# A change to a kernel

A Trainium2 kernel in raw Bass. Each change is traced through the code before it is run; then its result is given, and at the end why.

## The inputs

From the reference program:

~~~python
kernel_name = 'mk_hybrid_d1_jaxref_r8_e373a1'
~~~

The reference program's inputs, by name, type and shape:

~~~text
L0_attn_a_x: float32 [2, 1024, 128]
L0_attn_a_W_q: float32 [128, 1024]
L0_attn_a_W_k: float32 [128, 1024]
L0_attn_a_W_v: float32 [128, 1024]
L0_attn_a_content_bias: float32 [16, 64]
L0_attn_a_relative_bias: float32 [16, 64]
L0_attn_a_W_rel: float32 [64, 64]
L0_attn_a_b_rel: float32 [64]
L0_attn_a_W_o: float32 [1024, 128]
L0_attn_a_b_o: float32 [128]
L0_attn_b_w_qkv: float32 [128, 384]
L0_attn_b_b_qkv: float32 [384]
L0_attn_b_w_out: float32 [128, 128]
L0_attn_b_b_out: float32 [128]
L0_ffn_W_r: float32 [128, 128]
L0_ffn_W_k: float32 [128, 128]
L0_ffn_W_v: float32 [128, 128]
L0_ffn_mu_r: float32 [128]
L0_ffn_mu_k: float32 [128]
~~~

## The kernel

This version passes the check below. Parts that the changes do not touch are left out, as marked.

~~~python
from contextlib import ExitStack
import numpy as np
import concourse.bass as bass
from concourse import mybir
P = 128
E = 128
NB, NT = 2, 1024
BLK = NT // P
H, D = 16, 64
NP_ = H // 2
CH = 512
CB = CH // P
HALO = 16
SUB = 32
WIN = SUB + 2 * HALO
NW = CH // SUB
CK = CH + 2 * HALO
KH = CK // 2
SIDE = WIN
EDGE = HALO + SIDE
XC = CK + 2 * SIDE
NX = NW + 2
HB, DB = 16, 8
PARTS = 3
KROWS = PARTS * PARTS * DB
EPS = 1e-5
INF = 10000.0
SCALE = 1.0 / float(np.sqrt(np.float32(H * D)))
ALU = mybir.AluOpType
ACT = mybir.ActivationFunctionType
AX = mybir.AxisListType
# ... lines 32 to 34 left out
    inv = (1.0 / np.float32(10000.0) ** (np.arange(0, D, 2, dtype=np.float32) / np.float32(D))).astype(np.float64)
# ... lines 36 to 42 left out
        for blk in range(CB):
# ... lines 44 to 58 left out
def layouts(i):
# ... lines 60 to 63 left out
    w_out = a["L0_attn_b_w_out"].reshape(HB // 2, 2, 1, DB, E)
    w_out = np.broadcast_to(w_out, (HB // 2, 2, DB, DB, E)).reshape(HB // 2, P, E).transpose(1, 0, 2)
    return {
# ... lines 67 to 73 left out
        "brel": np.tile(a["L0_attn_a_b_rel"], 2)[:, None],
# ... lines 75 to 78 left out
        "wout": w_out, "bout": a["L0_attn_b_b_out"][None, :],
    }
def program(nc, ins, out_dram, split_dram, rq_dram):
    ctx = ExitStack()
    with ctx:
        def sb(name, shape, dt=F32):
            return ctx.enter_context(nc.sbuf_tensor(name, shape, dt))
        def sem(name):
            return ctx.enter_context(nc.semaphore(name))
        ps = ctx.enter_context(nc.psum_tensor("ps", [P, 8, 512], F32))
# ... lines 89 to 97 left out
        bo = sb("bo_sb", [1, E])
        bout = sb("bout_sb", [1, E])
# ... lines 100 to 105 left out
        wout = sb("wout_sb", [P, NP_, E])
# ... lines 107 to 116 left out
        ones = sb("ones", [1, P])
        mu_rest = sb("mu_rest", [P, 2])
        wvo = sb("wvo", [P, H, E])
# ... lines 120 to 129 left out
        arena = sb("arena", [P, 16384])
        zh = arena[:, 0:8192].rearrange("p (h t) -> p h t", h=H)
# ... lines 132 to 139 left out
        g_all = arena[:, 0:8192].rearrange("p (g t) -> p g t", g=NP_)
        r_buf = arena[:, 8192:16384].rearrange("p (g t) -> p g t", g=8)
# ... lines 142 to 146 left out
        xh = sb("xh", [P, CB, E])
# ... lines 148 to 155 left out
        x_mid = x_tok
        x_out = x1
# ... lines 158 to 163 left out
        rk = sb("rk", [P, NB * BLK, E])
        v_tok = sb("v_tok", [P, NB * BLK, E])
        parts = sb("parts", [P, 2, PARTS, CH], BF16)
        qs = wu[:].rearrange("p a g s d -> p (a g s d)").bitcast(BF16).rearrange("p (b h t) -> p b h t", b=2, h=2)
        ks = wvo[:].rearrange("p h e -> p (h e)").bitcast(BF16).rearrange("p (b h t) -> p b h t", b=2, h=2)
        rqx = qt[:].rearrange("p b h t -> p b (h t)")
        wf = xw[:].rearrange("p w e -> p (w e)")[:, 0:2 * 2 * BLK * DB * DB].rearrange("p (s h k a d) -> p s h k a d", s=2, h=2, k=BLK, a=DB)
        lbuf = kt[:].rearrange("p b h t -> p (b h t)")[:, 0:2 * NT].rearrange("p (b t) -> p b t", b=2)
# ... lines 172 to 179 left out
        ln = {k: {n: sem(f"{k}_{n}") for n in ("st", "mv", "lnv", "rstd", "xh", "t_ps", "t_ev")} for k in "fb"}
        names = "f_prev f_mix f_r_ps f_k_ps f_relu f_sq f_exp f_one f_sig f_v_ps f_gate f_out".split()
        f_prev, f_mix, f_r_ps, f_k_ps, f_relu, f_sq, f_exp, f_one, f_sig, f_v_ps, f_gate, f_out = map(sem, names)
# ... lines 183 to 186 left out
        names = "wf_done den_act den_dve ln_done r_act r_dve r_free o_ps x3_done out_stored".split()
        (wf_done, den_act, den_dve, ln_done, r_act, r_dve, r_free, o_ps, x3_done, out_stored) = map(sem, names)
        stack_in, rqx_in, z_done, g_done = ([sem(f"{n}{s}") for s in range(2)] for n in ("stack_in", "rqx_in", "z_done", "g_done"))
# ... lines 190 to 194 left out
        W_ALL = 16 * len(loads)
        def zh_view(v, par):
            return zh[:, par::2, 2 * v * SUB:(2 * v + 2) * SUB].rearrange("p g (w t) -> p w g t", w=2)
# ... lines 198 to 219 left out
        def ffn_pe(t, n):
            t.wait_ge(ln["f"]["xh"], n + 1)
            t.wait_ge(f_exp, n + START)
            for blk in range(CB):
                mm = t.transpose(ps[:, 5, blk * P:(blk + 1) * P], xh[:, blk, :], ident[:])
            mm.then_inc(ln["f"]["t_ps"], 1)
            t.wait_ge(f_mix, n * 2 + 2)
            t.wait_ge(f_relu, n + START)
            t.matmul(ps[:, 6, :], wk_t[:], fmix[:, 1, :], start=True, stop=True).then_inc(f_k_ps, 1)
            t.wait_ge(ln["f"]["t_ev"], n + 1)
            for blk in range(CB):
                mm = t.matmul(ps[:, 5, blk * P:(blk + 1) * P], fmix[:, 0, blk * P:(blk + 1) * P], wr_t[:], start=True, stop=True)
            mm.then_inc(f_r_ps, 1)
            t.wait_ge(f_sq, n + 1)
            t.wait_ge(f_gate, n + START)
            for blk in range(CB):
                mm = t.matmul(ps[:, 7, blk * P:(blk + 1) * P], fk2[:, blk * P:(blk + 1) * P], wv2_t[:], start=True, stop=True)
            mm.then_inc(f_v_ps, 1)
        def ffn_act(a, n, b, hf):
            ln_act(a, n, "f")
            a.wait_ge(ln["f"]["t_ps"], n + 1)
            a.copy(fx[:, bass.ds(b, 1), bass.ds(hf * CH + 1, CH)].rearrange("p a t -> p (a t)"), ps[:, 5, :]).then_inc(ln["f"]["t_ev"], 1)
            a.wait_ge(f_k_ps, n + 1)
            a.activation(fk[:], ps[:, 6, :], ACT.Relu).then_inc(f_relu, 1)
            a.wait_ge(f_relu, n + 1 + START)
            a.wait_ge(f_v_ps, n + START)
            a.activation(fk2[:], fk[:], ACT.Square).then_inc(f_sq, 1)
            a.wait_ge(f_r_ps, n + 1)
            a.activation(fe[:], ps[:, 5, :], ACT.Exp, scale=-1.0).then_inc(f_exp, 1)
        def ffn_dve(d, n, b, hf, src, res, dst):
            ln_dve(d, n, "f", src)
            d.wait_ge(ln["f"]["t_ev"], n + 1)
            cur = fx[:, bass.ds(b, 1), bass.ds(hf * CH + 1, CH)].rearrange("p a t -> p (a t)")
            prev = fx[:, bass.ds(b, 1), bass.ds(hf * CH, CH)].rearrange("p a t -> p (a t)")
            for k in (1, 0):
                d.tensor_scalar(fprev[:, k, :], prev, mu_rest[:, k:k + 1], None, ALU.mult).then_inc(f_prev, 1)
            for m, k in enumerate((1, 0)):
                d.wait_ge(f_prev, n * 2 + m + 1)
                d.scalar_tensor_tensor(fmix[:, k, :], cur, mu[:, k:k + 1], fprev[:, k, :], ALU.mult, ALU.add).then_inc(f_mix, 1)
            d.wait_ge(f_exp, n + 1 + START)
            d.tensor_scalar(fs[:], fe[:], 1.0, None, ALU.add).then_inc(f_one, 1)
            d.wait_ge(f_one, n + 1)
            d.reciprocal(fo[:], fs[:]).then_inc(f_sig, 1)
            d.wait_ge(f_sig, n + 1)
            d.wait_ge(f_v_ps, n + 1 + START)
            d.tensor_tensor(fs[:], ps[:, 7, :], fo[:], ALU.mult).then_inc(f_gate, 1)
            d.wait_ge(f_gate, n + 1 + START)
            d.tensor_tensor(dst, fs[:].rearrange("p (k e) -> p k e", e=E), res, ALU.add).then_inc(f_out, 1)
        START, START_DMA = 1, 16
        first = {
            "sp": (parts_stored, rq_stored, out_stored),
            "pool": (rot_done, norm_done, b_rot),
            "pe": (s_ps, pt_ps, pv_ps, y_ps, k_ps, f_v_ps, o_ps, z_done[0], z_done[1]),
            "act": (q_ev, k_ev, pt_ev, b_rqt, b_hi, f_exp, f_relu, exp_done, ln_done, r_act),
            "dve": (u_ev, x1_done, s_masked, b_qkv, b_r1, b_lo, x3_done, f_gate, r_dve, g_done[0], g_done[1]),
        }
        def start(eng, name):
            for s in first[name]:
                eng.sem_inc(s, START_DMA if name == "sp" else START)
        block = ctx.enter_context(nc.Block())
        @block.sync
        def _(sp):
            start(sp, "sp")
            sp.dma_start(x_tok[:], ins["x"]).then_inc(x_loaded, 16)
            for dst, name in loads:
                src = ins[name]
                sp.dma_start(dst[:] if not isinstance(dst, bass.AP) else dst, src).then_inc(w_loaded, 16)
            for buf in range(2):
                sp.dma_start(kt[D:P, buf, 0, :], ins["enc_k"]).then_inc(enc_loaded, 16)
                sp.dma_start(kt[0:D, buf, 1, :], ins["enc_k"]).then_inc(enc_loaded, 16)
            with sp.Fori(0, NB) as b:
                with sp.Fori(0, NT // CH) as hf:
                    c = b * 2 + hf
                    sp.wait_ge(b_lo, c * 2 + 2 + START)
                    for w in range(2):
                        sp.dma_start(split_dram[w, bass.ds(b, 1), :, :, bass.ds(hf * CH, CH)].rearrange("a s p t -> p (a s) t"),
                                     parts[:, w]).then_inc(parts_stored, 16)
                    sp.wait_ge(b_rqt, c + 1 + START)
                    sp.dma_start(rq_dram[bass.ds(b, 1), :, bass.ds(hf * CH, CH)].rearrange("a p t -> p (a t)"),
                                 rqt[:]).then_inc(rq_stored, 16)
            sp.wait_ge(parts_stored, 2 * 16 * NB * (NT // CH) + START_DMA)
            sp.wait_ge(rq_stored, 16 * NB * (NT // CH) + START_DMA)
            with sp.Fori(0, NB) as b:
                with sp.Fori(0, NP_ // 2) as pp:
                    for s in range(2):
                        sp.wait_ge(z_done[s], b * (NP_ // 2) + pp + START)
                        sp.wait_ge(g_done[s], b * (NP_ // 2) + pp + START)
                        for h in range(2):
                            row = (pp * 4 + (2 * s + h)) * DB
                            for side, dst in ((0, qs), (1, ks)):
                                src = split_dram[side, bass.ds(b, 1), :, bass.ds(row, DB), :].rearrange("a s p t -> (a s) p t")
                                if side == 0:
                                    src = src.unsqueeze(1).broadcast_to([PARTS, PARTS, DB, NT])
                                else:
                                    src = src.unsqueeze(0).broadcast_to([PARTS, PARTS, DB, NT])
                                for part in range(PARTS):
                                    sp.dma_start(dst[part * PARTS * DB:(part + 1) * PARTS * DB, s, h, :],
                                                 src[part]).then_inc(stack_in[s], 16)
                        src = rq_dram[bass.ds(b, 1), bass.ds(pp * 32 + 16 * s, 16), :].rearrange("a p t -> (a p) t")
                        sp.dma_start(rqx[:, s, :], src.unsqueeze(1).broadcast_to([16, DB, NT])).then_inc(rqx_in[s], 16)
                with sp.Fori(0, NT // CH) as hf:
                    n = b * 2 + hf
                    sp.wait_ge(f_out, n + 5)
                    sp.dma_start(out_dram[bass.ds(n, 1)].rearrange("a p k e -> p (a k) e"), x_out[:]).then_inc(out_stored, 16)
            sp.wait_ge(out_stored, 16 * NB * (NT // CH) + START_DMA)
        @block.gpsimd
        def _(pool):
# ... lines 327 to 391 left out
            with g.Fori(0, NB) as b:
                with g.Fori(0, NP_ // 2) as pp:
                    for s in range(2):
                        g.wait_ge(z_done[s], b * (NP_ // 2) + pp + START)
                        for h in range(2):
                            at = bass.ds((pp * 4 + (2 * s + h)) * DB, DB)
                            keys = bass.ds(b * BLK, BLK)
                            ins_ = g.tensor_tensor(wf[:, s, h], rk[:, keys, at].unsqueeze(3).broadcast_to([P, BLK, DB, DB]),
                                                   v_tok[:, keys, at].unsqueeze(2).broadcast_to([P, BLK, DB, DB]), ALU.mult)
                        ins_.then_inc(wf_done, 1)
        @block.tensor
        def _(pe):
# ... lines 404 to 439 left out
            with t.Fori(0, NB) as b:
                with t.Fori(0, NT // CH) as hf:
# ... lines 442 to 468 left out
                    def turn_probs(p):
                        t.wait_ge(norm_done, c * NP_ + p + 1 + START)
                        t.wait_ge(pt_ev, c * NP_ + p + START)
                        for blk in range(CB):
                            mm = t.transpose(ps[:, 7, blk * P:(blk + 1) * P], pr[:, p % 2, blk].rearrange("p h w -> p (h w)"), ident[:])
                        mm.then_inc(pt_ps, 1)
                    t.wait_ge(xc_ready, c + 1)
# ... lines 476 to 486 left out
                    for p in range(NP_):
                        if p + 1 < NP_:
                            proj(p + 1)
                        if p >= 1:
                            turn_probs(p - 1)
                        scores(p)
                    turn_probs(NP_ - 1)
# ... lines 494 to 507 left out
                    for blk in range(CB):
                        t.wait_ge(ze_ev, c * 8 + 2 * blk + 2)
                        t.wait_ge(zo_ev, c * 8 + 2 * blk + 2)
                        dst = ps[:, 4, blk * P:(blk + 1) * P]
                        for h in range(H):
                            t.matmul(dst, zh[:, h, blk * P:(blk + 1) * P], wvo[:, h, :], start=(h == 0), stop=False)
                        mm = t.matmul(dst, ones[:], bo[:], start=False, stop=True)
                    mm.then_inc(y_ps, 1)
# ... lines 516 to 537 left out
            with t.Fori(0, NB) as b:
                with t.Fori(0, NP_ // 2) as pp:
                    for s in range(2):
                        it = b * NP_ + pp * 2 + s
                        def den(gi, k):
                            h, jb = gi % 2, gi // 2
                            for ih in range(2):
                                mm = t.matmul(ps[:, k + ih, :], ks[0:KROWS, s, h, jb * P:(jb + 1) * P],
                                              qs[0:KROWS, s, h, ih * 512:(ih + 1) * 512], start=True, stop=True)
                            return mm
                        def den_a(n):
                            gi = 4 * (n // 3) + n % 3
                            if n >= 2:
                                t.wait_ge(ln_done, it * 12 + n - 1 + START)
                            else:
                                t.wait_ge(ln_done, it * 12 + START)
                            den(gi, 2 * (n % 2)).then_inc(den_act, 1)
                        def den_d(m):
                            t.wait_ge(r_dve, it * 4 + m + START)
                            den(4 * m + 3, 4).then_inc(den_dve, 1)
                        def z(jb):
                            m = jb // 2
                            t.wait_ge(r_act, it * 12 + 3 * m + (2 if jb % 2 == 0 else 3) + START)
                            if jb % 2:
                                t.wait_ge(r_dve, it * 4 + m + 1 + START)
                            for ih in range(2):
                                for h in range(2):
                                    mm = t.matmul(ps[D * h:D * (h + 1), 6 + ih, :], wf[:, s, h, jb].rearrange("p a d -> p (a d)"),
                                                  r_buf[:, 4 * (m % 2) + 2 * (jb % 2) + h, ih * 512:(ih + 1) * 512],
                                                  start=(jb == 0), stop=(jb == BLK - 1))
                            return mm
                        t.wait_ge(x3_done, b + START)
                        t.wait_ge(f_gate, b * 2 + 4 + START)
                        t.wait_ge(stack_in[s], (b * (NP_ // 2) + pp) * 192 + 192)
                        for m in range(4):
                            den_d(m)
                            den_a(3 * m)
                            if m:
                                z(2 * m - 2)
                            den_a(3 * m + 1)
                            den_a(3 * m + 2)
                            if m:
                                z(2 * m - 1).then_inc(r_free, 1)
                            else:
                                t.wait_ge(wf_done, it + 1)
                                t.wait_ge(g_done[1 - s], b * (NP_ // 2) + pp + s + START)
                        z(6)
                        z(7).then_inc(z_done[s], 1)
                t.wait_ge(g_done[1], (b + 1) * (NP_ // 2) + START)
                t.wait_ge(ln_done, b * 96 + 96 + START)
                for blk in range(BLK):
                    dst = ps[:, blk // CB, (blk % CB) * P:(blk % CB + 1) * P]
                    for p in range(NP_):
                        t.matmul(dst, g_all[:, p, blk * P:(blk + 1) * P], wout[:, p, :], start=(p == 0), stop=False)
                    mm = t.matmul(dst, ones[:], bout[:], start=False, stop=True)
                mm.then_inc(o_ps, 1)
                with t.Fori(0, NT // CH) as hf:
                    ffn_pe(t, b * 2 + hf + 4)
        @block.scalar
        def _(act):
# ... lines 598 to 617 left out
            with a.Fori(0, NB) as b:
                with a.Fori(0, NT // CH) as hf:
                    c = b * 2 + hf
                    def evac_proj(p):
                        a.wait_ge(q_ps, c * NP_ + p + 1)
                        a.wait_ge(s_ps, c * NP_ + max(p - 1, 0) + START)
                        a.activation(qt[0:D, p % 2, 0, :], ps[0:D, 0, :], ACT.Identity, bias=cb_pair[0:D, p:p + 1])
                        a.activation(qt[D:P, p % 2, 1, :], ps[D:P, 0, :], ACT.Identity, bias=cb_pair[D:P, p:p + 1]).then_inc(q_ev, 1)
                        a.wait_ge(k_ps, c * NP_ + p + 1 + START)
                        for par in range(2):
                            rows = slice(D * par, D * par + D)
                            ins_ = a.activation(kt[rows, p % 2, par, :].rearrange("p (a t) -> p a t", a=2), ps[rows, 3:5, 0:KH],
                                                ACT.Identity, bias=brel[rows, 0:1])
                        ins_.then_inc(k_ev, 1)
                    def exp_s(p):
                        a.wait_ge(sub_done, c * NP_ + p + 1)
                        a.wait_ge(pt_ps, c * NP_ + max(p - 1, 0) + START)
                        a.activation(pr[:, p % 2], sm[:, p % 2], ACT.Exp, scale=SCALE).then_inc(exp_done, 1)
                    def evac_probs(p):
                        a.wait_ge(pt_ps, c * NP_ + p + 1 + START)
                        if p == 0:
                            a.wait_ge(rq_stored, c * 16 + START_DMA)
                            a.wait_ge(b_rot, c + START)
                            a.wait_ge(b_lo, c * 2 + START)
                        a.copy(pt[:, p, :], ps[:, 7, :]).then_inc(pt_ev, 1)
# ... lines 643 to 648 left out
                    for p in range(NP_ + 1):
# ... lines 650 to 653 left out
                        if p >= 1:
                            evac_probs(p - 1)
# ... lines 656 to 675 left out
            with a.Fori(0, NB) as b:
                with a.Fori(0, NP_ // 2) as pp:
                    for s in range(2):
                        it = b * NP_ + pp * 2 + s
                        def log(n):
                            a.wait_ge(den_act, it * 12 + n + 1)
                            if n >= 2:
                                a.wait_ge(r_act, it * 12 + n - 1 + START)
                            else:
                                a.wait_ge(r_act, it * 12 + START)
                            a.activation(lbuf[:, n % 2, :], ps[:, 2 * (n % 2):2 * (n % 2) + 2, :].rearrange("p a t -> p (a t)"),
                                         ACT.Ln).then_inc(ln_done, 1)
                        def inv(n):
                            m = n // 3
                            a.wait_ge(ln_done, it * 12 + n + 1 + START)
                            if m >= 2:
                                a.wait_ge(r_free, it * 3 + m - 1)
                            else:
                                a.wait_ge(z_done[1 - s], b * (NP_ // 2) + pp + s + START)
                            a.activation(r_buf[:, 4 * (m % 2) + n % 3, :], lbuf[:, n % 2, :], ACT.Exp, scale=-1.0).then_inc(r_act, 1)
                        log(0)
                        for n in range(12):
                            if n + 1 < 12:
                                log(n + 1)
                            inv(n)
# ... lines 701 to 703 left out
        def _(dve):
# ... lines 705 to 737 left out
            with d.Fori(0, NB) as b:
                with d.Fori(0, NT // CH) as hf:
# ... lines 740 to 783 left out
                    d.wait_ge(b_qkv_ps, c + 1)
# ... lines 785 to 799 left out
            with d.Fori(0, NB) as b:
                with d.Fori(0, NP_ // 2) as pp:
                    for s in range(2):
                        it = b * NP_ + pp * 2 + s
                        for m in range(4):
                            d.wait_ge(den_dve, it * 4 + m + 1)
                            if m >= 2:
                                d.wait_ge(r_free, it * 3 + m - 1)
                            else:
                                d.wait_ge(z_done[1 - s], b * (NP_ // 2) + pp + s + START)
                            d.reciprocal(r_buf[:, 4 * (m % 2) + 3, :], ps[:, 4:6, :].rearrange("p a t -> p (a t)")).then_inc(r_dve, 1)
                        d.wait_ge(z_done[s], b * (NP_ // 2) + pp + 1 + START)
                        d.wait_ge(rqx_in[s], (b * (NP_ // 2) + pp) * 16 + 16)
                        d.wait_ge(o_ps, b + START)
                        d.tensor_tensor(g_all[:, bass.ds(pp * 2 + s, 1), :].rearrange("p a t -> p (a t)"),
                                        ps[:, 6:8, :].rearrange("p a t -> p (a t)"), rqx[:, s, :], ALU.mult).then_inc(g_done[s], 1)
                d.wait_ge(o_ps, b + 1 + START)
                x_b = x_mid[:, bass.ds(b * BLK, BLK), :]
                d.tensor_tensor(x_b, ps[:, 0:2, :].rearrange("p a (k e) -> p (a k) e", e=E), x_b, ALU.add).then_inc(x3_done, 1)
                with d.Fori(0, NT // CH) as hf:
                    n = b * 2 + hf
                    d.wait_ge(x3_done, b + 1 + START)
# ... lines 822 to 824 left out
def kernel(**inputs):
# ... lines 826 to 831 left out
    ins = {k: nc.dram_tensor(f"in_{k}", v.shape, mybir.dt.from_np(v.dtype), kind="ExternalInput").ap() for k, v in arrays.items()}
    out = nc.dram_tensor("out", [NB * NT // CH, P, CB, E], F32, kind="ExternalOutput").ap()
    split = nc.dram_tensor("split_parts", [2, NB, PARTS, P, NT], BF16, kind="Internal").ap()
    rq = nc.dram_tensor("rotated_q", [NB, P, NT], F32, kind="Internal").ap()
# ... lines 836 to 840 left out
~~~

## The check

Each version is built for the chip and then run in the instruction-level simulator with its race detector on. The run must end, and the outputs must be finite and agree with the reference within bounds. A version can fail by a data race, a semaphore race, a deadlock, NaN or inf, wrong values, a read of memory that it has not written, or a refusal by the build. The simulator fills memory that was never written with NaN and refuses most reads of bytes that still belong to an earlier tile.

## Change 1, to the kernel above

~~~diff
--- before.py
+++ after.py
@@ -76,7 +76,7 @@
         "wr_t": a["L0_ffn_W_r"].T, "wk_t": a["L0_ffn_W_k"].T, "wv2_t": a["L0_ffn_W_v"].T,
         "mu": np.stack([a["L0_ffn_mu_r"], a["L0_ffn_mu_k"]], 1),
         "wqkv": a["L0_attn_b_w_qkv"], "bqkv": np.broadcast_to(a["L0_attn_b_b_qkv"], (P, 3 * HB * DB)),
-        "wout": w_out, "bout": a["L0_attn_b_b_out"][None, :],
+        "wout": w_out, "bout": np.broadcast_to(a["L0_attn_b_b_out"], (P, E)),
     }
 def program(nc, ins, out_dram, split_dram, rq_dram):
     ctx = ExitStack()
@@ -96,7 +96,7 @@
         rb_t = sb("rb_t_sb", [D, H])
         brel = sb("brel_sb", [P, 1])
         bo = sb("bo_sb", [1, E])
-        bout = sb("bout_sb", [1, E])
+        bout = sb("bout_sb", [P, E])
         wr_t = sb("wr_t_sb", [P, E])
         wk_t = sb("wk_t_sb", [P, E])
         wv2_t = sb("wv2_t_sb", [P, E])
@@ -137,7 +137,9 @@
         wv_t = arena[0:D, 2048:4096].rearrange("p (h e) -> p h e", h=H)
         wo = arena[0:D, 4096:6144].rearrange("p (h e) -> p h e", h=H)
         xn = arena[:, 6144:8192].rearrange("p (k e) -> p k e", e=E)
-        g_all = arena[:, 0:8192].rearrange("p (g t) -> p g t", g=NP_)
+        z_sb = arena[:, 0:2048].rearrange("p (s t) -> p s t", s=2)
+        g_sb = arena[:, 2048:4096].rearrange("p (s t) -> p s t", s=2)
+        half_ln = arena[:, 4096:4608]
         r_buf = arena[:, 8192:16384].rearrange("p (g t) -> p g t", g=8)
         stat = sb("stat", [P, NB * BLK, 6])
         mv = sb("mv", [P, NB * BLK, 2])
@@ -184,9 +186,10 @@
                  "parts_stored rq_stored").split()
         (b_qkv_ps, b_qkv, b_min, b_exp, b_elu, b_t1, b_t2, b_rot, b_qk_t, b_rq_t, b_hi, b_r1, b_mid, b_lo, b_rqt,
          parts_stored, rq_stored) = map(sem, names)
-        names = "wf_done den_act den_dve ln_done r_act r_dve r_free o_ps x3_done out_stored".split()
-        (wf_done, den_act, den_dve, ln_done, r_act, r_dve, r_free, o_ps, x3_done, out_stored) = map(sem, names)
-        stack_in, rqx_in, z_done, g_done = ([sem(f"{n}{s}") for s in range(2)] for n in ("stack_in", "rqx_in", "z_done", "g_done"))
+        names = "wf_done den_act ln_done r_act r_free item_ps item_done b_bias out_stored".split()
+        (wf_done, den_act, ln_done, r_act, r_free, item_ps, item_done, b_bias, out_stored) = map(sem, names)
+        stack_in, rqx_in, z_done, z_ev, g_done = ([sem(f"{n}{s}") for s in range(2)]
+                                                  for n in ("stack_in", "rqx_in", "z_done", "z_ev", "g_done"))
         loads = [(ident, "ident"), (wq, "wq"), (wk, "wk"), (wq_t, "wq_t"), (wv_t, "wv_t"), (wo, "wo"), (rel, "rel"),
                  (cb_pair, "cb_pair"), (cb_t, "cb_t"), (rb_t, "rb_t"), (brel, "brel"), (bo, "bo"), (bout, "bout"),
                  (wr_t, "wr_t"), (wk_t, "wk_t"), (wv2_t, "wv2_t"), (mu, "mu"), (wqkv, "wqkv"), (bqkv, "bqkv"),
@@ -266,16 +269,43 @@
             d.wait_ge(f_gate, n + 1 + START)
             d.tensor_tensor(dst, fs[:].rearrange("p (k e) -> p k e", e=E), res, ALU.add).then_inc(f_out, 1)
         START, START_DMA = 1, 16
+        RF = 2
         first = {
             "sp": (parts_stored, rq_stored, out_stored),
-            "pool": (rot_done, norm_done, b_rot),
-            "pe": (s_ps, pt_ps, pv_ps, y_ps, k_ps, f_v_ps, o_ps, z_done[0], z_done[1]),
-            "act": (q_ev, k_ev, pt_ev, b_rqt, b_hi, f_exp, f_relu, exp_done, ln_done, r_act),
-            "dve": (u_ev, x1_done, s_masked, b_qkv, b_r1, b_lo, x3_done, f_gate, r_dve, g_done[0], g_done[1]),
+            "pool": (rot_done, norm_done, b_rot, g_done[0], g_done[1]),
+            "pe": (s_ps, pt_ps, pv_ps, y_ps, k_ps, f_v_ps, z_done[0], z_done[1]),
+            "act": (q_ev, k_ev, pt_ev, b_rqt, b_hi, f_exp, f_relu, exp_done),
+            "dve": (u_ev, x1_done, s_masked, b_qkv, b_r1, b_lo, f_gate),
         }
         def start(eng, name):
             for s in first[name]:
                 eng.sem_inc(s, START_DMA if name == "sp" else START)
+            if name == "pe":
+                eng.sem_inc(r_free, RF)
+        NI = NB * NP_ // 2
+        ACT_LIST = [0, 1, 2, 4, 5, 6, 8, 9, 10, 12, 13, 15, 14]
+        NA = len(ACT_LIST)
+        ITEMS = [("U", 0), ("U", 1), ("U", 2), ("U", 3), ("O", 0), ("U", 4), ("U", 5), ("O", 1), ("U", 6)]
+        PER = len(ITEMS)
+        def turn_no(i, s):
+            return 2 * i + s
+        def items_of(it):
+            if isinstance(it, int) and it == 0:
+                return [x for x in ITEMS if x[0] == "U"], 0
+            return ITEMS, it * PER - 2
+        def before(i, s):
+            return (i, 0) if s else (i - 1, 1)
+        def if_any(eng, s, n):
+            if not isinstance(n, int) or n > 0:
+                eng.wait_ge(s, n)
+        def turns(eng, body):
+            for s in range(2):
+                body(0, s)
+            with eng.Fori(1, NI - 1) as i:
+                for s in range(2):
+                    body(i, s)
+            for s in range(2):
+                body(NI - 1, s)
         block = ctx.enter_context(nc.Block())
         @block.sync
         def _(sp):
@@ -299,28 +329,24 @@
                                  rqt[:]).then_inc(rq_stored, 16)
             sp.wait_ge(parts_stored, 2 * 16 * NB * (NT // CH) + START_DMA)
             sp.wait_ge(rq_stored, 16 * NB * (NT // CH) + START_DMA)
-            with sp.Fori(0, NB) as b:
-                with sp.Fori(0, NP_ // 2) as pp:
-                    for s in range(2):
-                        sp.wait_ge(z_done[s], b * (NP_ // 2) + pp + START)
-                        sp.wait_ge(g_done[s], b * (NP_ // 2) + pp + START)
-                        for h in range(2):
-                            row = (pp * 4 + (2 * s + h)) * DB
-                            for side, dst in ((0, qs), (1, ks)):
-                                src = split_dram[side, bass.ds(b, 1), :, bass.ds(row, DB), :].rearrange("a s p t -> (a s) p t")
-                                if side == 0:
-                                    src = src.unsqueeze(1).broadcast_to([PARTS, PARTS, DB, NT])
-                                else:
-                                    src = src.unsqueeze(0).broadcast_to([PARTS, PARTS, DB, NT])
-                                for part in range(PARTS):
-                                    sp.dma_start(dst[part * PARTS * DB:(part + 1) * PARTS * DB, s, h, :],
-                                                 src[part]).then_inc(stack_in[s], 16)
-                        src = rq_dram[bass.ds(b, 1), bass.ds(pp * 32 + 16 * s, 16), :].rearrange("a p t -> (a p) t")
-                        sp.dma_start(rqx[:, s, :], src.unsqueeze(1).broadcast_to([16, DB, NT])).then_inc(rqx_in[s], 16)
-                with sp.Fori(0, NT // CH) as hf:
-                    n = b * 2 + hf
-                    sp.wait_ge(f_out, n + 5)
-                    sp.dma_start(out_dram[bass.ds(n, 1)].rearrange("a p k e -> p (a k) e"), x_out[:]).then_inc(out_stored, 16)
+            with sp.Fori(0, NI) as i:
+                for s in range(2):
+                    it = turn_no(i, s)
+                    sp.wait_ge(z_done[s], i + START)
+                    for h in range(2):
+                        b, row = it // NP_, ((it % NP_) * 2 + h) * DB
+                        for side, dst in ((0, qs), (1, ks)):
+                            src = split_dram[side, bass.ds(b, 1), :, bass.ds(row, DB), :].rearrange("a s p t -> (a s) p t")
+                            src = src.unsqueeze(1 - side).broadcast_to([PARTS, PARTS, DB, NT])
+                            for part in range(PARTS):
+                                sp.dma_start(dst[part * PARTS * DB:(part + 1) * PARTS * DB, s, h, :],
+                                             src[part]).then_inc(stack_in[s], 16)
+                    sp.wait_ge(g_done[s], i + START)
+                    src = rq_dram[bass.ds(it // NP_, 1), bass.ds((it % NP_) * 16, 16), :].rearrange("a p t -> (a p) t")
+                    sp.dma_start(rqx[:, s, :], src.unsqueeze(1).broadcast_to([16, DB, NT])).then_inc(rqx_in[s], 16)
+            with sp.Fori(0, NB * NT // CH) as n:
+                sp.wait_ge(f_out, n + 5)
+                sp.dma_start(out_dram[bass.ds(n, 1)].rearrange("a p k e -> p (a k) e"), x_out[:]).then_inc(out_stored, 16)
             sp.wait_ge(out_stored, 16 * NB * (NT // CH) + START_DMA)
         @block.gpsimd
         def _(pool):
@@ -389,16 +415,26 @@
                                     t1[:, :, HB:], t2[:, :, HB:], ALU.add).then_inc(b_rot, 1)
             g.wait_ge(b_rot, NB * (NT // CH) + START)
             g.wait_ge(b_qkv, NB * (NT // CH) + START)
-            with g.Fori(0, NB) as b:
-                with g.Fori(0, NP_ // 2) as pp:
-                    for s in range(2):
-                        g.wait_ge(z_done[s], b * (NP_ // 2) + pp + START)
-                        for h in range(2):
-                            at = bass.ds((pp * 4 + (2 * s + h)) * DB, DB)
-                            keys = bass.ds(b * BLK, BLK)
-                            ins_ = g.tensor_tensor(wf[:, s, h], rk[:, keys, at].unsqueeze(3).broadcast_to([P, BLK, DB, DB]),
-                                                   v_tok[:, keys, at].unsqueeze(2).broadcast_to([P, BLK, DB, DB]), ALU.mult)
-                        ins_.then_inc(wf_done, 1)
+            def features(i, s):
+                b, p = turn_no(i, s) // NP_, turn_no(i, s) % NP_
+                for h in range(2):
+                    at, keys = bass.ds((2 * p + h) * DB, DB), bass.ds(b * BLK, BLK)
+                    ins_ = g.tensor_tensor(wf[:, s, h], rk[:, keys, at].unsqueeze(3).broadcast_to([P, BLK, DB, DB]),
+                                           v_tok[:, keys, at].unsqueeze(2).broadcast_to([P, BLK, DB, DB]), ALU.mult)
+                ins_.then_inc(wf_done, 1)
+            def gather(i, s):
+                it = turn_no(i, s)
+                g.wait_ge(z_ev[s], i + 1)
+                g.wait_ge(rqx_in[s], (i + 1) * 16)
+                if not isinstance(i, int) or i > 0:
+                    g.wait_ge(item_ps, it * PER - 2 - PER + 8)
+                g.tensor_tensor(g_sb[:, s, :], z_sb[:, s, :], rqx[:, s, :], ALU.mult).then_inc(g_done[s], 1)
+                if not isinstance(i, int) or i < NI - 1:
+                    g.wait_ge(z_done[s], i + 1 + START)
+                    features(i + 1, s)
+            features(0, 0)
+            features(0, 1)
+            turns(g, gather)
         @block.tensor
         def _(pe):
             t = nc.tensor
@@ -472,6 +508,15 @@
                         for blk in range(CB):
                             mm = t.transpose(ps[:, 7, blk * P:(blk + 1) * P], pr[:, p % 2, blk].rearrange("p h w -> p (h w)"), ident[:])
                         mm.then_inc(pt_ps, 1)
+                    def values_out(blk):
+                        t.wait_ge(ze_ev, c * 8 + 2 * blk + 2)
+                        t.wait_ge(zo_ev, c * 8 + 2 * blk + 2)
+                        dst = ps[:, 4, blk * P:(blk + 1) * P]
+                        for h in range(H):
+                            t.matmul(dst, zh[:, h, blk * P:(blk + 1) * P], wvo[:, h, :], start=(h == 0), stop=False)
+                        mm = t.matmul(dst, ones[:], bo[:], start=False, stop=True)
+                        if blk == CB - 1:
+                            mm.then_inc(y_ps, 1)
                     t.wait_ge(xc_ready, c + 1)
                     t.wait_ge(b_qkv, c + START)
                     t.wait_ge(x1_done, c + START)
@@ -487,9 +532,10 @@
                     for p in range(NP_):
                         if p + 1 < NP_:
                             proj(p + 1)
-                        if p >= 1:
-                            turn_probs(p - 1)
+                        if p >= 2:
+                            turn_probs(p - 2)
                         scores(p)
+                    turn_probs(NP_ - 2)
                     turn_probs(NP_ - 1)
                     t.wait_ge(pt_ev, c * NP_ + NP_ + START)
                     t.wait_ge(q_ev, c * NP_ + NP_ + START)
@@ -505,14 +551,9 @@
                                 mm = t.matmul(ps[:, 2 * (v % 2) + par, w2 * 256:(w2 + 1) * 256].rearrange("p (g t) -> p g t", g=NP_),
                                               xw[rows, w + 2 * (1 - par), :], pt[rows, :, w * SUB:(w + 1) * SUB], start=True, stop=True)
                             mm.then_inc(pv_ps, 1)
-                    for blk in range(CB):
-                        t.wait_ge(ze_ev, c * 8 + 2 * blk + 2)
-                        t.wait_ge(zo_ev, c * 8 + 2 * blk + 2)
-                        dst = ps[:, 4, blk * P:(blk + 1) * P]
-                        for h in range(H):
-                            t.matmul(dst, zh[:, h, blk * P:(blk + 1) * P], wvo[:, h, :], start=(h == 0), stop=False)
-                        mm = t.matmul(dst, ones[:], bo[:], start=False, stop=True)
-                    mm.then_inc(y_ps, 1)
+                        if v % 2 and v > 1:
+                            values_out(v // 2 - 1)
+                    values_out(CB - 1)
                     ffn_pe(t, c)
                     t.wait_ge(ln["b"]["xh"], c + 1)
                     t.wait_ge(ln["f"]["t_ev"], c + 1)
@@ -535,64 +576,97 @@
                     mm.then_inc(b_rq_t, 1)
             t.wait_ge(b_rqt, 4 + START)
             t.wait_ge(b_r1, 8 + START)
-            with t.Fori(0, NB) as b:
-                with t.Fori(0, NP_ // 2) as pp:
-                    for s in range(2):
-                        it = b * NP_ + pp * 2 + s
-                        def den(gi, k):
-                            h, jb = gi % 2, gi // 2
-                            for ih in range(2):
-                                mm = t.matmul(ps[:, k + ih, :], ks[0:KROWS, s, h, jb * P:(jb + 1) * P],
-                                              qs[0:KROWS, s, h, ih * 512:(ih + 1) * 512], start=True, stop=True)
-                            return mm
-                        def den_a(n):
-                            gi = 4 * (n // 3) + n % 3
-                            if n >= 2:
-                                t.wait_ge(ln_done, it * 12 + n - 1 + START)
-                            else:
-                                t.wait_ge(ln_done, it * 12 + START)
-                            den(gi, 2 * (n % 2)).then_inc(den_act, 1)
-                        def den_d(m):
-                            t.wait_ge(r_dve, it * 4 + m + START)
-                            den(4 * m + 3, 4).then_inc(den_dve, 1)
-                        def z(jb):
-                            m = jb // 2
-                            t.wait_ge(r_act, it * 12 + 3 * m + (2 if jb % 2 == 0 else 3) + START)
-                            if jb % 2:
-                                t.wait_ge(r_dve, it * 4 + m + 1 + START)
-                            for ih in range(2):
-                                for h in range(2):
-                                    mm = t.matmul(ps[D * h:D * (h + 1), 6 + ih, :], wf[:, s, h, jb].rearrange("p a d -> p (a d)"),
-                                                  r_buf[:, 4 * (m % 2) + 2 * (jb % 2) + h, ih * 512:(ih + 1) * 512],
-                                                  start=(jb == 0), stop=(jb == BLK - 1))
-                            return mm
-                        t.wait_ge(x3_done, b + START)
-                        t.wait_ge(f_gate, b * 2 + 4 + START)
-                        t.wait_ge(stack_in[s], (b * (NP_ // 2) + pp) * 192 + 192)
-                        for m in range(4):
-                            den_d(m)
-                            den_a(3 * m)
-                            if m:
-                                z(2 * m - 2)
-                            den_a(3 * m + 1)
-                            den_a(3 * m + 2)
-                            if m:
-                                z(2 * m - 1).then_inc(r_free, 1)
-                            else:
-                                t.wait_ge(wf_done, it + 1)
-                                t.wait_ge(g_done[1 - s], b * (NP_ // 2) + pp + s + START)
-                        z(6)
-                        z(7).then_inc(z_done[s], 1)
-                t.wait_ge(g_done[1], (b + 1) * (NP_ // 2) + START)
-                t.wait_ge(ln_done, b * 96 + 96 + START)
-                for blk in range(BLK):
-                    dst = ps[:, blk // CB, (blk % CB) * P:(blk % CB + 1) * P]
-                    for p in range(NP_):
-                        t.matmul(dst, g_all[:, p, blk * P:(blk + 1) * P], wout[:, p, :], start=(p == 0), stop=False)
-                    mm = t.matmul(dst, ones[:], bout[:], start=False, stop=True)
-                mm.then_inc(o_ps, 1)
-                with t.Fori(0, NT // CH) as hf:
-                    ffn_pe(t, b * 2 + hf + 4)
+            def den(s, gi, ih, bank):
+                h, jb = gi % 2, gi // 2
+                return t.matmul(ps[:, bank, :], ks[0:KROWS, s, h, jb * P:(jb + 1) * P],
+                                qs[0:KROWS, s, h, ih * 512:(ih + 1) * 512], start=True, stop=True)
+            def den_a(i, s, n):
+                no = turn_no(i, s) * NA + n
+                bank = 2 * ((s * NA + n) % 2)
+                if_any(t, ln_done, no - 1)
+                gi = ACT_LIST[n]
+                if gi == 15:
+                    mm = den(s, gi, 1, bank)
+                else:
+                    den(s, gi, 0, bank)
+                    mm = den(s, gi, 1, bank + 1)
+                mm.then_inc(den_act, 1)
+            def item(i, s, k):
+                items, base = items_of(turn_no(i, s))
+                kind, j = items[k]
+                bank = 4 + (s + k) % 2
+                if_any(t, item_done, base + k - 1)
+                if kind == "U":
+                    mm = den(s, 4 * (j // 2) + 3, j % 2, bank)
+                else:
+                    pi, ps_ = before(i, s)
+                    t.wait_ge(g_done[ps_], pi + 1 + START)
+                    p = turn_no(pi, ps_) % NP_
+                    for blk in range(CB):
+                        at = (j * CB + blk) * P
+                        mm = t.matmul(ps[:, bank, blk * P:(blk + 1) * P], g_sb[:, ps_, at:at + P],
+                                      wout[:, bass.ds(p, 1), :].rearrange("p a e -> p (a e)"), start=True, stop=True)
+                mm.then_inc(item_ps, 1)
+            def items(i, s, names):
+                lst, _ = items_of(turn_no(i, s))
+                for x in names:
+                    if x in lst:
+                        item(i, s, lst.index(x))
+            def z(i, s, jb):
+                it, m = turn_no(i, s), jb // 2
+                t.wait_ge(r_act, it * NA + 3 * m + (2 if jb % 2 == 0 else 3 if m < 3 else 4))
+                if jb % 2:
+                    lst, base = items_of(it)
+                    t.wait_ge(item_done, base + lst.index(("U", min(2 * m + 1, 6))) + 1)
+                for ih in range(2):
+                    for h in range(2):
+                        mm = t.matmul(ps[D * h:D * (h + 1), 6 + ih, :], wf[:, s, h, jb].rearrange("p a d -> p (a d)"),
+                                      r_buf[:, 4 * (m % 2) + 2 * (jb % 2) + h, ih * 512:(ih + 1) * 512],
+                                      start=(jb == 0), stop=(jb == BLK - 1))
+                return mm
+            def turn_pe(i, s):
+                it = turn_no(i, s)
+                for m in range(4):
+                    if m < 3:
+                        ni, ns, nm = i, s, m + 1
+                    else:
+                        (ni, ns), nm = ((i, 1) if s == 0 else (i + 1, 0)), 0
+                    more = m < 3 or s == 0 or not isinstance(i, int) or i < NI - 1
+                    new = [n for n in range(NA) if ACT_LIST[n] // 4 == nm] if more else []
+                    halves = [("U", j) for j in (2 * nm, 2 * nm + 1) if j < 7] if more else []
+                    if m == 1:
+                        halves = [("O", 0)] + halves
+                    if m == 2:
+                        halves = [("O", 1)] + halves
+                    if more and nm == 0:
+                        t.wait_ge(stack_in[ns], (ni + 1) * 192)
+                    items(ni, ns, halves[:1])
+                    for n in new[:1]:
+                        den_a(ni, ns, n)
+                    if m == 0:
+                        t.wait_ge(wf_done, it + 1)
+                        pi, ps_ = before(i, s)
+                        if_any(t, z_ev[ps_], pi + 1)
+                    z(i, s, 2 * m)
+                    items(ni, ns, halves[1:2])
+                    for n in new[1:3]:
+                        den_a(ni, ns, n)
+                    items(ni, ns, halves[2:])
+                    mm = z(i, s, 2 * m + 1)
+                    for n in new[3:]:
+                        den_a(ni, ns, n)
+                    mm.then_inc(r_free, 1)
+            t.wait_ge(stack_in[0], 192)
+            items(0, 0, [("U", 0)])
+            den_a(0, 0, 0)
+            den_a(0, 0, 1)
+            items(0, 0, [("U", 1)])
+            den_a(0, 0, 2)
+            turns(t, turn_pe)
+            for j in range(2):
+                item(NI, 0, j)
+            with t.Fori(0, NB * NT // CH) as n:
+                ffn_pe(t, n + 4)
         @block.scalar
         def _(act):
             a = nc.scalar
@@ -651,8 +725,9 @@
                             exp_s(p - 1)
                         if p + 1 < NP_:
                             evac_proj(p + 1)
-                        if p >= 1:
-                            evac_probs(p - 1)
+                        if p >= 2:
+                            evac_probs(p - 2)
+                    evac_probs(NP_ - 1)
                     for v in range(NW // 2):
                         a.wait_ge(pv_ps, c * 16 + 2 * v + 1 + START)
                         a.wait_ge(y_ps, c + START)
@@ -673,31 +748,43 @@
                     a.wait_ge(b_rq_t, c + 1)
                     a.wait_ge(rq_stored, c * 16 + START_DMA)
                     a.copy(rqt[:], ps[:, 5, :]).then_inc(b_rqt, 1)
+            def parts_of(s, n):
+                k = (s * NA + n) % 2
+                gi = ACT_LIST[n]
+                r = r_buf[:, gi % 8, :]
+                if gi == 15:
+                    return ps[:, 2 * k, :], lbuf[:, k, 0:512], r[:, 512:1024]
+                return ps[:, 2 * k:2 * k + 2, :].rearrange("p a t -> p (a t)"), lbuf[:, k, :], r
+            def log(i, s, n):
+                no = turn_no(i, s) * NA + n
+                src, buf, _ = parts_of(s, n)
+                a.wait_ge(den_act, no + 1)
+                if_any(a, r_act, no - 1)
+                a.activation(buf, src, ACT.Ln).then_inc(ln_done, 1)
+            def inv(i, s, n):
+                it, no = turn_no(i, s), turn_no(i, s) * NA + n
+                _, buf, dst = parts_of(s, n)
+                a.wait_ge(ln_done, no + 1)
+                a.wait_ge(r_free, it * 4 + ACT_LIST[n] // 4 - 1 + RF)
+                a.activation(dst, buf, ACT.Exp, scale=-1.0).then_inc(r_act, 1)
+            def copy_sums(i, s):
+                a.wait_ge(z_done[s], i + 1 + START)
+                a.wait_ge(g_done[s], i + START)
+                a.copy(z_sb[:, s, :], ps[:, 6:8, :].rearrange("p a t -> p (a t)")).then_inc(z_ev[s], 1)
+            def turn_act(i, s):
+                last = isinstance(i, int) and i == NI - 1 and s == 1
+                for n in range(NA):
+                    if n + 1 < NA:
+                        log(i, s, n + 1)
+                    elif not last:
+                        log(*((i, 1) if s == 0 else (i + 1, 0)), 0)
+                    inv(i, s, n)
+                    if n == 0 and not (isinstance(i, int) and i == 0 and s == 0):
+                        copy_sums(*before(i, s))
+            log(0, 0, 0)
+            turns(a, turn_act)
+            copy_sums(NI - 1, 1)
             with a.Fori(0, NB) as b:
-                with a.Fori(0, NP_ // 2) as pp:
-                    for s in range(2):
-                        it = b * NP_ + pp * 2 + s
-                        def log(n):
-                            a.wait_ge(den_act, it * 12 + n + 1)
-                            if n >= 2:
-                                a.wait_ge(r_act, it * 12 + n - 1 + START)
-                            else:
-                                a.wait_ge(r_act, it * 12 + START)
-                            a.activation(lbuf[:, n % 2, :], ps[:, 2 * (n % 2):2 * (n % 2) + 2, :].rearrange("p a t -> p (a t)"),
-                                         ACT.Ln).then_inc(ln_done, 1)
-                        def inv(n):
-                            m = n // 3
-                            a.wait_ge(ln_done, it * 12 + n + 1 + START)
-                            if m >= 2:
-                                a.wait_ge(r_free, it * 3 + m - 1)
-                            else:
-                                a.wait_ge(z_done[1 - s], b * (NP_ // 2) + pp + s + START)
-                            a.activation(r_buf[:, 4 * (m % 2) + n % 3, :], lbuf[:, n % 2, :], ACT.Exp, scale=-1.0).then_inc(r_act, 1)
-                        log(0)
-                        for n in range(12):
-                            if n + 1 < 12:
-                                log(n + 1)
-                            inv(n)
                 with a.Fori(0, NT // CH) as hf:
                     ffn_act(a, b * 2 + hf + 4, b, hf)
         @block.vector
@@ -781,6 +868,9 @@
                     ffn_dve(d, c, b, hf, lambda k: x1[:, k, :], x1[:], x_mid[:, bass.ds(c * CB, CB), :])
                     d.wait_ge(f_out, c + 1)
                     ln_dve(d, c, "b", lambda k: x_mid[:, bass.ds(c * CB + k, 1), :].rearrange("p a e -> p (a e)"))
+                    d.wait_ge(ln["b"]["xh"], c + 1)
+                    x_c = x_mid[:, bass.ds(c * CB, CB), :]
+                    d.tensor_tensor(x_c, x_c, bout[:].unsqueeze(1).broadcast_to([P, CB, E]), ALU.add).then_inc(b_bias, 1)
                     d.wait_ge(b_qkv_ps, c + 1)
                     bias = lambda lo, hi: bqkv[:, lo:hi].unsqueeze(1).broadcast_to([P, CB, hi - lo])
                     d.tensor_tensor(qkv[:], ps[:, 0:CB, 0:2 * E], bias(0, 2 * E), ALU.add)
@@ -797,28 +887,38 @@
                         d.wait_ge(b_mid, c * 2 + side + 1)
                         d.wait_ge(b_r1, c * 2 + side + 1 + START)
                         d.tensor_tensor(parts[:, side, 2, :], rest[:, side, :], parts[:, side, 1, :], ALU.subtract).then_inc(b_lo, 1)
+            def take(i, s, k):
+                it = turn_no(i, s)
+                lst, base = items_of(it)
+                kind, j = lst[k]
+                bank = 4 + (s + k) % 2
+                if kind == "U":
+                    m = j // 2
+                    d.wait_ge(r_free, it * 4 + m - 1 + RF)
+                    d.wait_ge(item_ps, base + k + 1)
+                    d.reciprocal(r_buf[:, (4 * m + 3) % 8, (j % 2) * 512:(j % 2 + 1) * 512], ps[:, bank, :]).then_inc(item_done, 1)
+                else:
+                    b = turn_no(*before(i, s)) // NP_
+                    at = x_mid[:, bass.ds(b * BLK + j * CB, CB), :]
+                    d.wait_ge(item_ps, base + k + 1)
+                    if_any(d, item_done, base + k + 1 - PER + (1 if isinstance(it, int) and it <= 1 else 0))
+                    d.tensor_tensor(at, ps[:, bank, :].rearrange("p (k e) -> p k e", e=E), at, ALU.add).then_inc(item_done, 1)
+            def turn_dve(i, s):
+                for k in range(len(items_of(turn_no(i, s))[0])):
+                    take(i, s, k)
+            d.wait_ge(b_bias, NB * (NT // CH))
+            turns(d, turn_dve)
+            total = NB * NP_ * PER - 2
+            for j in range(2):
+                b = NB - 1
+                at = x_mid[:, b * BLK + j * CB:b * BLK + (j + 1) * CB, :]
+                d.wait_ge(item_ps, total + j + 1)
+                d.wait_ge(item_done, total)
+                d.tensor_tensor(at, ps[:, 4 + j, :].rearrange("p (k e) -> p k e", e=E), at, ALU.add).then_inc(item_done, 1)
+            d.wait_ge(item_done, total + 2)
             with d.Fori(0, NB) as b:
-                with d.Fori(0, NP_ // 2) as pp:
-                    for s in range(2):
-                        it = b * NP_ + pp * 2 + s
-                        for m in range(4):
-                            d.wait_ge(den_dve, it * 4 + m + 1)
-                            if m >= 2:
-                                d.wait_ge(r_free, it * 3 + m - 1)
-                            else:
-                                d.wait_ge(z_done[1 - s], b * (NP_ // 2) + pp + s + START)
-                            d.reciprocal(r_buf[:, 4 * (m % 2) + 3, :], ps[:, 4:6, :].rearrange("p a t -> p (a t)")).then_inc(r_dve, 1)
-                        d.wait_ge(z_done[s], b * (NP_ // 2) + pp + 1 + START)
-                        d.wait_ge(rqx_in[s], (b * (NP_ // 2) + pp) * 16 + 16)
-                        d.wait_ge(o_ps, b + START)
-                        d.tensor_tensor(g_all[:, bass.ds(pp * 2 + s, 1), :].rearrange("p a t -> p (a t)"),
-                                        ps[:, 6:8, :].rearrange("p a t -> p (a t)"), rqx[:, s, :], ALU.mult).then_inc(g_done[s], 1)
-                d.wait_ge(o_ps, b + 1 + START)
-                x_b = x_mid[:, bass.ds(b * BLK, BLK), :]
-                d.tensor_tensor(x_b, ps[:, 0:2, :].rearrange("p a (k e) -> p (a k) e", e=E), x_b, ALU.add).then_inc(x3_done, 1)
                 with d.Fori(0, NT // CH) as hf:
                     n = b * 2 + hf
-                    d.wait_ge(x3_done, b + 1 + START)
                     d.wait_ge(out_stored, n * 16 + START_DMA)
                     ffn_dve(d, n + 4, b, hf, lambda k: x_mid[:, bass.ds(n * CB + k, 1), :].rearrange("p a e -> p (a e)"),
                             x_mid[:, bass.ds(n * CB, CB), :], x_out[:])
~~~

### Trace

1. The diff in order, facts only.
 - `layouts`: `bout` becomes a (P, E) broadcast; the SBUF `bout` becomes `[P, E]`.
 - Arena: `g_all` is replaced by `z_sb` (0:2048), `g_sb` (2048:4096) and `half_ln` (4096:4608).
 - Semaphores: `den_dve`, `r_dve`, `o_ps`, `x3_done` go; `item_ps`, `item_done`, `b_bias`, `z_ev[2]` come.
 - `first`: `g_done` moves to pool, `ln_done` and `r_act` lose START, `r_free` gets RF = 2. New helpers are `turn_no`, `items_of`, `before`, `if_any`, `turns`.
 - SP: one loop over `i` loads `qs`, `ks`, `rqx`.
 - Pool: `features` writes `wf`; `gather` writes `g_sb` and increments `g_done`.
 - PE: `values_out` is interleaved (bank 4), `turn_probs` lags by two, and `den_a` (banks 0-3), `item` (4, 5), `z` (6, 7), `turn_pe` are new or rewritten.
 - ACT: `evac_probs` lags by two; `log`, `inv`, `copy_sums` are new or rewritten.
 - DVE: a bias add on `x_mid`, `take`, and a tail of two adds.

2. `bout`. The SBUF slot was `[1, E]`, reserved on every partition, so `[P, E]` costs the same 512 bytes per partition. The DVE operand `bout[:].unsqueeze(1).broadcast_to([P, CB, E])` matches `x_c`. Does the add come before LN "b" has read `x_mid`? `d.wait_ge(ln["b"]["xh"], c + 1)` stands between. The lines of `ln_dve` and `ln_act` are left out, but PE uses the same count to mean that `xh` is ready. The bias is added once per chunk, and `b_bias` reaches 4, the value of `NB * (NT // CH)`.

3. Lag of two in the probabilities. PE turns 0..5 inside the loop at p = 2..7, then 6 and 7. ACT evacuates 0..6 at p = 2..8, then 7. Can they lock? Turn p-2 at PE trip p needs `pt_ev` = c*8 + p-2 + START, which is evacuation p-3, at ACT trip p-1. That trip needs `exp_s(p-2)`, whose scores PE issued at trip p-2, and `q_ps` of p, issued at trip p-1. `exp_s(p)` overwrites `pr[:, p % 2]` after `pt_ps` = c*8 + p-1 + START, so transpose p-2 is complete. Nothing here blocks on the printed lines; `scores`, `proj`, `norm` and `sub_max` are left out.

4. `values_out`. v = 3, 5, 7 give blk 0, 1, 2, and blk 3 follows. Block 0 spans windows 0..3, that is v = 0 and 1, and waits `ze_ev`, `zo_ev` >= c*8 + 2. Block 3 waits c*8 + 8. Only blk 3 increments `y_ps`, once per chunk as before. The PV matmuls use banks 0..3 and `values_out` uses bank 4, whose previous y was consumed before `x1_done` >= c + START.

5. Denominator pipeline, turn 0. `den_a` number `no` waits `ln_done` >= no-1, so log no-2 has left its bank pair; the pair is 2*(no % 2), because 26i is even. Entry 15 uses one bank and writes row 7, columns 512:1024, while `("U", 6)` writes row 7, columns 0:512. `log` waits `r_act` >= no-1, so `lbuf` slot no % 2 is free. `inv` of group m waits `r_free` >= it*4 + m-1+2: m = 0 gives 1, m = 1 gives 2, m = 2 gives 3, which is the first z pair done. These close.

6. Items, turns 0 and 1. Turn 0 has seven U items and base 0; turn 1 has base 7. Turn 0, k = 6 is in bank 4; turn 1, k = 0 is in bank 4 + 1 = 5. `item_done` >= base + k - 1 frees the bank used two items back. `z(0,0,7)` waits `r_act` >= 9 + 4 = 13, all of the turn, and `item_done` >= 7. Turn 0 closes.

7. Entry to the new phase. Do banks 6 and 7 still have readers from `ffn_dve` or `ffn_act`, now that the `f_gate` wait is gone? PE waits `b_r1` >= 8 + START, a count DVE makes after its fourth FFN, and DVE waited there on `f_gate` and, through `f_exp`, on ACT. `b_rqt` >= 4 + START covers bank 5. That closes it.

8. Handshake at the end of a turn. Consumers of `z_done`:
 - `copy_sums`: `a.wait_ge(z_done[s], i + 1 + START)`
 - `gather`: `g.wait_ge(z_done[s], i + 1 + START)`
 - SP: `sp.wait_ge(z_done[s], i + START)`

 Who raises it? `start(pe)` adds 1 to each. The removed block had `z(7).then_inc(z_done[s], 1)`. In the new `turn_pe` each m ends with `mm = z(i, s, 2 * m + 1)`, the rest of `new`, then `mm.then_inc(r_free, 1)`, for m = 0, 1, 2 and also 3. `z` itself only returns `mm`. `den`, `den_a` and `item` increment `den_act` or `item_ps`. The prologue and the last two `item(NI, 0, j)` calls do not touch `z_done` either.

9. Might a left-out line raise it? The unmarked PE remainder is the first phase, before this loop, and the removed block is printed whole. In the passing code `z(7)` was the producer, with counts equal to turns, so a second hidden producer would have broken those counts. `z_done[0]` and `z_done[1]` stay at 1.

10. Running it forward.
 - SP, i = 0: needs 1, so both stacks load; `stack_in` reaches 192 in each. At i = 1 it needs `z_done[0]` >= 2 and stops.
 - PE, turn (0,0): z pairs 0..3 run, `r_free` goes 2 to 6, and the first denominators of (0,1) are issued, with `stack_in[1]` at 192.
 - ACT, turn (0,1), n = 0: `log` of 1, `inv` of 0, then `copy_sums(0, 0)` waits `z_done[0]` >= 0+1+1 = 2 with the value 1. It stops.
 - PE, turn (0,1), m = 0: `if_any(t, z_ev[0], 1)`; `z_ev[0]` gets its first count only from `copy_sums(0, 0)`. It stops.
 - Pool: `gather(0, 0)` waits `z_ev[0]` >= 1. It stops.
 - DVE takes the issued U items of turn 1, then waits on `item_ps`. It stops.

 No engine holding the missing count can move, on any schedule.

11. Remaining places. `g_sb` reuse waits `item_ps` at it*9 - 11 + 8: turn 2 gives 15, which is turn 1's item k = 7, `("O", 1)`, the last read of turn 0's product. The late `then_inc` on `mm` attaches to the z matmul, a real engine instruction, which is how the Trainium skill's PSUM page wants a completion signalled. The tail expects `item_done` = 16*9 - 2 = 142, consistent with the bases. The `g_sb` reuse and the tail are not reached.

12. Weighing. The phase before the hang shows no unordered access on the printed lines, and its new waits are satisfiable. The missing increment of `z_done` is certain on every schedule and stops ACT, PE, Pool, SP and DVE during the second turn. The forecast is a deadlock.

Verdict before the run: it deadlocks (chance of passing: 3 in 100).

### Result

The version deadlocked.

~~~text
DeadlockException: Deadlock detected!
simulate(): machine quiescent with 6 timeline(s) still parked — deadlock:
  The program has branches, so an instruction said to be still to come may never run.
  Core 0: SP is stuck at I-3980 (FusedRegOps, just before kernel.py:342): z_done0 (Sem201) is 1 and must be >= 2. Everything found on this core that adds to it has run; PE I-634 (EventSemaphore, just before kernel.py:446) is the last in program order.
  Core 0: ACT is stuck at I-2584 (EventSemaphore, just before kernel.py:773): z_done0 (Sem201) is 1 and must be >= 2. Everything found on this core that adds to it has run; PE I-634 (EventSemaphore, just before kernel.py:446) is the last in program order.
  Core 0: PE is stuck at I-1468 (EventSemaphore, just before kernel.py:623): z_ev0 (Sem203) is 0 and must be >= 1. ACT I-2585 (TensorCopy, kernel.py:773) would add 1, but comes 1 instruction after I-2584, where ACT is stuck; 2 more instructions would add to it.
  Core 0: PL is stuck at I-500 (EventSemaphore, just before kernel.py:431): z_ev0 (Sem203) is 0 and must be >= 1. ACT I-2585 (TensorCopy, kernel.py:773) would add 1, but comes 1 instruction after I-2584, where ACT is stuck; 2 more instructions would add to it.
  Core 0: DVE is stuck at I-3593 (Reciprocal, kernel.py:899): item_ps (Sem193) is 10 and must be >= 11. PE I-1474 (Matmult, kernel.py:581) would add 1, but comes 5 instructions after I-1468, where PE is stuck; 43 more instructions would add to it.
~~~

## Trying a fix

Steps 8 and 10 found it: z_done0 stays at 1, parking SP and ACT at 2. PE must raise z_done[s] after each z(7); r_free already holds that matmul's increment. Separately, item(NI, 0, j) selects ("U", 0) and ("U", 1); the tail needs both "O" items.

~~~diff
--- before.py
+++ after.py
@@ -293,4 +293,6 @@
             if isinstance(it, int) and it == 0:
                 return [x for x in ITEMS if x[0] == "U"], 0
+            if isinstance(it, int) and it == 2 * NI:
+                return [x for x in ITEMS if x[0] == "O"], it * PER - 2
             return ITEMS, it * PER - 2
         def before(i, s):
@@ -657,4 +659,7 @@
                         den_a(ni, ns, n)
                     mm.then_inc(r_free, 1)
+                    if m == 3:
+                        t.wait_ge(r_free, it * 4 + 4 + RF)
+                        t.sem_inc(z_done[s], 1)
             t.wait_ge(stack_in[0], 192)
             items(0, 0, [("U", 0)])
~~~

The wait for r_free at it * 4 + 4 + RF makes the sequencer's increment follow the completed z(7), whose own increment supplies that count. The tail keeps base 142 and banks 4 and 5, but now multiplies turn 15's g_sb by wout, after g_done[1] reaches 9. Later turns have not run before, so a left-out dependency or a hidden value error is the remaining risk; the printed counts close. Chance of passing: 83 in 100.

The patched version passed the check.

The pass confirms the pair of edits: turns run on past `z_done`. It does not test the tail hunk alone, so that the unmended tail would give wrong values is read from the code, and no run showed them; the patched version was not run on a chip. The patch cures the fault. PE now waits for each turn's last z matmul before it goes on to the next turn's `turn_pe` code, though that turn's first items and denominators are already issued; this adds slightly more order than the consumers need.

## Why change 1 failed

The deciding rule comes from the code: a wait above the sum of all increments never ends. Before the change `z(7).then_inc(z_done[s], 1)` supplied one increment per turn. The Trainium skill's page on debugging hangs lists unsatisfiable semaphore waits as a cause, so a chip would hang as well.

For the tail the rule is that a matching count does not show which work was done. Before, the loop `for p in range(NP_)` summed every product into the output.

The trace in hindsight. The forecast was right, with the right cause. Steps 8 to 10 decided it, and the message confirms where each engine stopped. Step 9's doubt about a left-out producer is settled by the message. Steps 2, 3, 4 and 7 leaned partly on left-out lines.

One fault was missed. Step 11 checked the tail's count, 142, but not the entries that `items[k]` picks there. DVE would have added denominators to `x_mid` in place of the last product. Wrong values are likely from that, but no run had the tail unmended and the hang gone. In the patched version `items_of` returns the two "O" entries for that call.

To carry over. When a rewrite moves a completion increment from one semaphore to another, list every remaining wait on the old one and sum its increments. Where a helper picks work by list index, look up which entry each special call at the tail selects.
